# A change to a kernel

A Trainium2 kernel in raw Bass. Each change is traced through the code before it is run; then its result is given, and at the end why.

## The inputs

From the reference program:

~~~python
kernel_name = 'mk_cond_seq_d1_seqx_r4_7206e9'
~~~

The reference program's inputs, by name, type and shape:

~~~text
x: float32 [16, 256, 256]
cond_1024: float32 [16, 256]
L0_cond_W_ada: float32 [256, 256]
L0_cond_b_ada: float32 [256]
L0_cond_ln1_g: float32 [256]
L0_cond_ln1_b: float32 [256]
L0_cond_Wqkv: float32 [3072, 256]
L0_cond_qn_g: float32 [64]
L0_cond_qn_b: float32 [64]
L0_cond_kn_g: float32 [64]
L0_cond_kn_b: float32 [64]
L0_cond_Wout: float32 [256, 1024]
L0_cond_mlp_g: float32 [256]
L0_cond_mlp_b: float32 [256]
L0_cond_Wgate: float32 [8, 256]
L0_cond_fc1s: float32 [8, 1024, 256]
L0_cond_b1s: float32 [8, 1024]
L0_cond_fc2s: float32 [8, 256, 1024]
L0_cond_b2s: float32 [8, 256]
~~~

## The kernel

This version passes the check below. Parts that the changes do not touch are left out, as marked.

~~~python
import numpy as np
import concourse.bass as bass
from concourse import mybir
from contextlib import ExitStack
F32 = mybir.dt.float32
F32R = mybir.dt.float32r
BF16 = mybir.dt.bfloat16
I32 = mybir.dt.int32
U32 = mybir.dt.uint32
ALU = mybir.AluOpType
ACT = mybir.ActivationFunctionType
AX = mybir.AxisListType
P = 128
B, N, D = 16, 256, 256
H, HD = 16, 64
E, DD = 8, 1024
TOK = B * N
CAP = TOK // E
EPS = 1e-5
TT = N // P
DC = D // P
HC = DD // P
UNITS = H // 2
GU = UNITS // 2
GW = GU * 2 * HD
TILES = TOK // P
KT = CAP // P
ROW = D + E
BIG = 4096.0
BITS = 30
NEWTON = 3
FIRST_LOOPED, LAST_LOOPED = 2, B - 2
CHUNKS = {(7, 0): ("q", 0), (7, 1): ("k", 0), (0, 0): ("q", 1), (0, 1): ("k", 1), (1, 0): ("v", 0), (1, 1): ("v", 1),
          (3, 0): ("q", 0), (3, 1): ("k", 0), (4, 0): ("q", 1), (4, 1): ("k", 1), (5, 0): ("v", 0), (5, 1): ("v", 1)}
ODD_STEPS = (0, 1, 7)
def group_of(b, hp):
    return b * 2 + (3 if hp == 7 else 1 if hp in ODD_STEPS else 2)
def batch_slots(b):
    cur, nxt, prv = 0 <= b < B, b + 1 < B, 1 <= b <= B
    out = [(hp, pos, name, "act") for (hp, pos), (name, _) in CHUNKS.items() if (cur if hp < 2 else nxt)]
    if prv:
        out += [(0, 2, "wout", "dve"), (6, 0, "tokT", "act"), (6, 1, "gate", "dve")]
    if nxt:
        out += [(1, 2, "xT", "act")]
    return sorted(out)
# ... lines 46 to 48 left out
    def hit(kind, b, key):
        totals[kind] = totals.get(kind, 0) + 1
        table[kind, b, key] = totals[kind]
# ... lines 52 to 73 left out
COUNTS = make_counts()
def through(kind, b, key):
    if isinstance(b, int):
        return COUNTS[kind, b, key]
    first, second = COUNTS[kind, FIRST_LOOPED, key], COUNTS[kind, FIRST_LOOPED + 1, key]
    step = second - first
    assert COUNTS[kind, LAST_LOOPED, key] == first + step * (LAST_LOOPED - FIRST_LOOPED)
    return b * step + (first - step * FIRST_LOOPED)
def bank_free(b, key):
    bi = b if isinstance(b, int) else FIRST_LOOPED + 1
    if ("free", bi, key) not in COUNTS:
        return None
    who, count = COUNTS["free", bi, key]
    if isinstance(b, int):
        return who, count
    who1, c1 = COUNTS["free", bi + 1, key]
    who0, c0 = COUNTS["free", bi - 1, key]
    assert who0 == who1 == who and c1 - count == count - c0
    return who, b * (c1 - count) + (count - (c1 - count) * bi)
def slot_bank(b, key):
    return COUNTS["bank", b if isinstance(b, int) else FIRST_LOOPED, key]
class Need:
    def __init__(self, eng):
        self.eng = eng
    def __call__(self, sem, count):
        if isinstance(count, int) and count <= 0:
            return
        self.eng.wait_ge(sem, count)
def over_batches(eng, batch):
    batch(-1, cur=False, nxt=True, prv=False)
    batch(0, cur=True, nxt=True, prv=False)
    batch(1, cur=True, nxt=True, prv=True)
    with eng.Fori(FIRST_LOOPED, LAST_LOOPED + 1) as b:
        batch(b, cur=True, nxt=True, prv=True)
    batch(B - 1, cur=True, nxt=False, prv=True)
    batch(B, cur=False, nxt=False, prv=True)
def build(nc, x, condT, w_adaT, vecs, w_qkvT, w_outT, w_gateT, experts, b2s, consts, out):
    ctx = ExitStack()
    with ctx:
        place = [ctx]
        def sb(name, shape, dt=F32):
            return place[0].enter_context(nc.sbuf_tensor(name, shape, dt))
        def ps(name, shape):
            return ctx.enter_context(nc.psum_tensor(name, shape, F32))
        def sem(name):
            return ctx.enter_context(nc.semaphore(name))
        rows_dram = nc.dram_tensor("rows_dram", [TOK, ROW], F32, kind="Internal").ap()
        list_dram = nc.dram_tensor("list_dram", [E * CAP], F32, kind="Internal").ap()
        NV = vecs.shape[1]
        NCON = consts.shape[1]
        vec = sb("vec", [P, NV])
        con = sb("con", [P, NCON])
        LN1_G, LN1_B, B_ADA, MLP_G, MLP_B, GQ, BQ, GK, BK = 0, 2, 4, 6, 8, 10, 11, 12, 13
# ... lines 127 to 135 left out
        scope = ExitStack()
        place[0] = scope
# ... lines 138 to 157 left out
        NH = 4 * GU * 2
# ... lines 159 to 168 left out
        V = [sb(f"V{i}", [P, TT, GU * 256]) for i in range(2)]
# ... lines 170 to 185 left out
        place[0] = ctx
        NP = 2 * P
# ... lines 188 to 200 left out
        first4 = sb("first4", [P, 4])
        zeros = sb("zeros", [P, P])
        rank_a = sb("rank_a", [P, 2, P])
        rank_e = sb("rank_e", [P, 2, P])
        rank = sb("rank", [P, 2, P])
        rank_i = sb("rank_i", [P, TILES * E], I32)
        rank_hi = sb("rank_hi", [P, TILES * E], I32)
        rank_lo = sb("rank_lo", [P, TILES * E], I32)
        RA, RB = 32, 16
        one_a = sb("one_a", [P, TILES * E, RA], BF16)
        one_b = sb("one_b", [P, TILES * E, RB], BF16)
        val_b = sb("val_b", [P, TILES, 2, E // 4, 4 * RB], BF16)
        parts = sb("parts", [P, 2, 2, 4 * RB])
        index_a = sb("index_a", [P, 2, RB])
        lists = sb("lists", [E * KT, P])
        index = sb("index", [P, E * KT], I32)
        FC = DC * DD + HC * D + HC
        fcw = [sb(f"fcw{i}", [P, FC]) for i in range(2)]
        b2_sb = sb("b2_sb", [P, E, D])
        got = [sb(f"got{i}", [P, KT, ROW]) for i in range(2)]
        gT = sb("gT", [P, DC, CAP])
        yT = sb("yT", [P, HC, CAP])
        ysum = sb("ysum", [P, 2, D])
        yout = [sb(f"yout{i}", [P, KT, D]) for i in range(2)]
        pq = ps("pq", [P, 512])
        ch = [ps(f"ch{i}", [P, 512]) for i in range(2)]
        mx = ps("mx", [P, 1024])
        sc = ps("sc", [P, 1024])
        av = ps("av", [P, 512])
        con_in = sem("con_in")
        w_in = sem("w_in")
# ... lines 232 to 273 left out
        class Chain:
            def __init__(self, eng, semaphore, base=0):
                self.eng, self.sem, self.base, self.n = eng, semaphore, base, 0
            def count(self):
                return self.base + self.n
            def base_loop(self, base):
                self.kept, self.base = self.base, self.base + base
            def base_end(self, base):
                self.base = self.kept + base
            def __call__(self, ins):
                self.n += 1
                ins.then_inc(self.sem, 1)
                self.eng.wait_ge(self.sem, self.count())
        logits_ready = sem("logits_ready")
        exp_done = sem("exp_done")
# ... lines 289 to 301 left out
        list_in = sem("list_in")
        lists_transposed = sem("lists_transposed")
        index_ready = sem("index_ready")
        b2_in = sem("b2_in")
        fc_in = [sem(f"fc_in{i}") for i in range(2)]
        gathered = [sem(f"gathered{i}") for i in range(2)]
        scattered = sem("scattered")
        g_transposed = sem("g_transposed")
        gT_ready = sem("gT_ready")
        fc1_done = sem("fc1_done")
        gelu_done = sem("gelu_done")
        fc2_done = sem("fc2_done")
        fc2_read = sem("fc2_read")
        y_ready = sem("y_ready")
        block = ctx.enter_context(nc.Block())
        def wraw(c, v):
            if v == 0:
                return qn[c][:, :, :].rearrange("p a n -> p (a n)")
            return V[c][:, 0, :]
        def over_experts(eng, expert):
            with eng.Fori(0, E // 2 - 1) as i:
                expert(i * 2, 0, False)
                expert(i * 2 + 1, 1, False)
            expert(E - 2, 0, False)
            expert(E - 1, 1, True)
        def phase23_sync(sp):
            need = Need(sp)
            sp.wait_ge(logits_ready, 1)
            sp.dma_start(b2_sb[:, :, :].rearrange("p e d -> p (e d)"),
                         b2s.rearrange("(o e) d -> o (e d)", o=1).to_broadcast([P, E * D])).then_inc(b2_in, 16)
            def load(e, par):
                src = experts[e] if isinstance(e, int) else experts[bass.ds(e, 1)].rearrange("o p n -> p (o n)")
                sp.dma_start(fcw[par][:, :], src).then_inc(fc_in[par], 16)
            load(0, 0)
            load(1, 1)
            sp.wait_ge(gates_ready, 1)
            sp.dma_start(rows_dram[:, D:ROW].rearrange("(t p) e -> p t e", p=P), gates[:, :, :]).then_inc(gates_out, 16)
            sp.wait_ge(index_a_ready, 1)
            sp.dma_start(list_dram.rearrange("(h q b) -> q h b", h=2, b=RB), index_a[:, :, :]).then_inc(list_out, 16)
            sp.wait_ge(list_out, 16)
            sp.dma_start(lists[:, :], list_dram.rearrange("(m p) -> m p", p=P)).then_inc(list_in, 16)
            def expert(e, par, last):
                need(fc2_done, (e + 1) * KT)
                load(e + 2, par)
            with sp.Fori(0, E // 2 - 1) as i:
                expert(i * 2, 0, False)
                expert(i * 2 + 1, 1, False)
        def phase23_pool(pool):
            pool.wait_ge(index_ready, 1)
            pool.wait_ge(gates_out, 16)
            pool.wait_ge(row_out, B * 16)
            pool.wait_ge(tok_out, B * 16)
            def gather(e):
                par = e % 2
                if e >= 2:
                    pool.wait_ge(y_ready, e - 1)
                for k in range(KT):
                    nc.gpsimd.indirect_dma_start(
                        out=got[par][:, k, :], out_offset=None, in_=rows_dram,
                        in_offset=bass.IndirectOffsetOnAxis(ap=index[:, e * KT + k:e * KT + k + 1].bitcast(U32), axis=0),
                        compute_op=ALU.bypass).then_inc(gathered[par], 16)
            gather(0)
            gather(1)
            for e in range(E):
                pool.wait_ge(y_ready, e + 1)
                if e >= 1:
                    pool.wait_ge(scattered, 16 * KT * e)
                for k in range(KT):
                    nc.gpsimd.indirect_dma_start(
                        out=out.rearrange("b n d -> (b n) d"),
                        out_offset=bass.IndirectOffsetOnAxis(ap=index[:, e * KT + k:e * KT + k + 1].bitcast(U32), axis=0),
                        in_=yout[e % 2][:, k, :], in_offset=None,
                        compute_op=ALU.add).then_inc(scattered, 16)
                if e + 2 < E:
                    gather(e + 2)
            pool.wait_ge(scattered, 16 * KT * E)
        def phase23_scalar(act):
            act.wait_ge(logits_ready, 1)
            nc.scalar.activation(gates[:, :, :], gates[:, :, :], ACT.Exp).then_inc(exp_done, 1)
            def expert(e, par, last):
                act.wait_ge(g_transposed, e + 1)
                for c in range(DC):
                    ins = nc.scalar.activation(gT[:, c, :], mx[:, c * CAP:(c + 1) * CAP], ACT.Identity,
                                               bias=vec[:, MLP_B + c:MLP_B + c + 1], scale=vec[:, MLP_G + c:MLP_G + c + 1])
                ins.then_inc(gT_ready, 1)
                for hc in range(HC):
                    act.wait_ge(fc1_done, e * HC + hc + 1)
                    nc.scalar.activation(yT[:, hc, :], ch[hc % 2][:, :], ACT.Gelu_apprx_tanh,
                                         bias=fcw[par][:, FC - HC + hc:FC - HC + hc + 1]).then_inc(gelu_done, 1)
            over_experts(act, expert)
        def phase23_tensor(pe):
            pe.wait_ge(gates_ready, 1)
            for blk in range(2):
                ins = nc.tensor.transpose(mx[:, blk * P:(blk + 1) * P],
                                          gates[:, blk * 16:(blk + 1) * 16, :].rearrange("p t e -> p (t e)"), ident)
            ins.then_inc(gates_transposed, 1)
            with pe.Fori(0, BITS) as i:
                pe.wait_ge(counted_ready, i + 1)
                nc.tensor.matmul(av[:, 0:1], same_b[:, :], cnt[:, :], start=True, stop=True).then_inc(totals_ready, 1)
            pe.wait_ge(n4_ready, 1)
            nc.tensor.matmul(av[:, 4:8], earlier_tile, n4[:, :], start=True, stop=False)
            nc.tensor.matmul(av[:, 4:8], same_expert, d4[:, :], start=False, stop=True).then_inc(firsts_ready, 1)
            pe.wait_ge(rank_ready, 1)
            for blk in range(2):
                ins = nc.tensor.transpose(mx[:, 512 + blk * P:512 + (blk + 1) * P], rank[:, blk, :], ident)
            ins.then_inc(rank_transposed, 1)
            pe.wait_ge(hot_ready, 1)
            for t in range(TILES):
                for h in range(2):
                    ins = nc.tensor.matmul(ch[h][:, 0:P], one_a[:, t * E + 4 * h:t * E + 4 * h + 4, :].rearrange("p e a -> p (e a)"),
                                           val_b[:, t, :, h, :], start=(t == 0), stop=(t == TILES - 1))
            ins.then_inc(lists_ready, 1)
            pe.wait_ge(list_in, 16)
            nc.tensor.transpose(pq[:, 0:E * KT], lists[:, :], ident[0:E * KT, 0:E * KT]).then_inc(lists_transposed, 1)
            pe.wait_ge(gathered[0], 16 * KT)
            for c in range(DC):
                for k in range(KT):
                    ins = nc.tensor.transpose(mx[:, c * CAP + k * P:c * CAP + (k + 1) * P], got[0][:, k, c * P:(c + 1) * P], ident)
            ins.then_inc(g_transposed, 1)
            def expert(e, par, last, turn):
                w1 = fcw[par][:, 0:DC * DD].rearrange("p (c h) -> p c h", c=DC)
                w2 = fcw[par][:, DC * DD:DC * DD + HC * D].rearrange("p (c d) -> p c d", c=HC)
                pe.wait_ge(fc_in[par], (turn + 1) * 16)
                pe.wait_ge(gT_ready, e + 1)
                for hc in range(HC):
                    if not (isinstance(e, int) and e == 0 and hc < 2):
                        if hc < 2 and par == 0:
                            pe.wait_ge(gelu_done, e * HC)
                        else:
                            pe.wait_ge(gelu_done, e * HC + hc - 1)
                    for c in range(DC):
                        ins = nc.tensor.matmul(ch[hc % 2][:, :], w1[:, c, hc * P:(hc + 1) * P], gT[:, c, :], start=(c == 0), stop=(c == DC - 1))
                    ins.then_inc(fc1_done, 1)
                if not last:
                    pe.wait_ge(gathered[1 - par], (turn + 1 + par) * (16 * KT))
                    for c in range(DC):
                        for k in range(KT):
                            ins = nc.tensor.transpose(mx[:, c * CAP + k * P:c * CAP + (k + 1) * P], got[1 - par][:, k, c * P:(c + 1) * P], ident)
                    ins.then_inc(g_transposed, 1)
                pe.wait_ge(gelu_done, (e + 1) * HC)
                for k in range(KT):
                    bank = (av, pq)[k % 2]
                    if k < 2:
                        if not (isinstance(e, int) and e == 0):
                            pe.wait_ge(fc2_read, e * KT + k - 1)
                    else:
                        pe.wait_ge(fc2_read, e * KT + k - 1)
                    for hc in range(HC):
                        ins = nc.tensor.matmul(bank[:, 0:D], yT[:, hc, k * P:(k + 1) * P], w2[:, hc, :], start=(hc == 0), stop=(hc == HC - 1))
                    ins.then_inc(fc2_done, 1)
            expert(0, 0, False, 0)
            expert(1, 1, False, 0)
            with pe.Fori(1, E // 2 - 1) as i:
                expert(i * 2, 0, False, i)
                expert(i * 2 + 1, 1, False, i)
            expert(E - 2, 0, False, E // 2 - 1)
            expert(E - 1, 1, True, E // 2 - 1)
        def phase23_vector(dve, chain):
            need = Need(dve)
            V_ = nc.vector
            dve.wait_ge(dve_read, 2 * B)
            chain(V_.tensor_reduce(top[:, :], logit[:, :, :], AX.X, ALU.max))
            top3 = top[:, :].rearrange("p (t o) -> p t o", o=1).to_broadcast([P, TILES, E])
            V_.tensor_tensor(gates[:, :, :], logit[:, :, :], top3, ALU.subtract).then_inc(logits_ready, 1)
            dve.wait_ge(exp_done, 1)
            chain(V_.tensor_reduce(top[:, :], gates[:, :, :], AX.X, ALU.add))
            chain(V_.reciprocal(top[:, :], top[:, :]))
            V_.tensor_tensor(gates[:, :, :], gates[:, :, :], top3, ALU.mult).then_inc(gates_ready, 1)
            V_.memset(zeros[:, :], 0.0)
            V_.memset(d4[:, :], 0.0)
# ... lines 472 to 476 left out
            with dve.Fori(0, BITS) as i:
                chain.base_loop(i * 4)
                chain(V_.tensor_tensor(trial[:, :], thr[:, :], bit[:, :], ALU.bitwise_or))
                V_.tensor_scalar(hit[:, :], gT_[:, :, :].rearrange("p b t -> p (b t)"), trial[:, :].bitcast(F32), 0.0,
                                 ALU.is_ge, ALU.add, accum_out=cnt[:, :]).then_inc(counted_ready, 1)
                chain(V_.tensor_scalar(bit[:, :], bit[:, :], 1, None, ALU.logical_shift_right))
                dve.wait_ge(totals_ready, i + 1)
# ... lines 484 to 507 left out
            chain(V_.tensor_scalar(above[:, :, :], above[:, :, :], -BIG, BIG, ALU.mult, ALU.add))
            V_.tensor_tensor(rank[:, :, :], rank_a[:, :, :], above[:, :, :], ALU.add).then_inc(rank_ready, 1)
            dve.wait_ge(rank_transposed, 1)
            chain(V_.tensor_copy(rank_i[:, :], mx[:, 512:512 + NP]))
            V_.tensor_scalar(rank_hi[:, :], rank_i[:, :], 4, None, ALU.logical_shift_right)
            chain(V_.tensor_scalar(rank_lo[:, :], rank_i[:, :], RB - 1, None, ALU.bitwise_and))
            TE = TILES * E
            def spread(ap, k):
                return ap.rearrange("p (n o) -> p n o", o=1).to_broadcast([P, TE, k])
            def ramp(k):
                return iota32[:, 0:k].rearrange("p (o k) -> p o k", o=1).to_broadcast([P, TE, k])
# ... lines 519 to 522 left out
            V_.tensor_tensor(val_b[:, :, 1, :, :].rearrange("p t h c -> p t (h c)") if False else val_b[:, :, 1, :, :], hot,
                             tileno.rearrange("p (t o q) -> p t o q", o=1, q=1).to_broadcast([P, TILES, 2, 4 * RB]), ALU.mult).then_inc(hot_ready, 1)
            dve.wait_ge(lists_ready, 1)
            for h in range(2):
                ins = V_.tensor_copy(parts[:, h, :, :].rearrange("p v c -> p (v c)"), ch[h][:, 0:P])
            chain(ins)
            for h in range(2):
                for e in range(4):
                    q = slice(32 * e, 32 * e + 32)
                    ins = V_.scalar_tensor_tensor(index_a[q, h, :], parts[q, h, 1, e * RB:(e + 1) * RB], float(P),
                                                  parts[q, h, 0, e * RB:(e + 1) * RB], ALU.mult, ALU.add)
            ins.then_inc(index_a_ready, 1)
            dve.wait_ge(lists_transposed, 1)
            V_.tensor_copy(index[:, :], pq[:, 0:E * KT]).then_inc(index_ready, 1)
            dve.wait_ge(b2_in, 16)
            def expert(e, par, last):
                for k in range(KT):
                    dve.wait_ge(fc2_done, e * KT + k + 1)
                    if k == 0 and not (isinstance(e, int) and e < 2):
                        dve.wait_ge(scattered, (e - 1) * (16 * KT))
                    b2 = (b2_sb[:, e, :] if isinstance(e, int) else
                          b2_sb[:, :, :].rearrange("p e d -> p (e d)")[:, bass.ds(e * D, D)])
                    w = (got[par][:, k, D + e:D + e + 1] if isinstance(e, int) else got[par][:, k, bass.ds(e + D, 1)])
                    ins = V_.tensor_tensor(ysum[:, k % 2, :], (av, pq)[k % 2][:, 0:D], b2, ALU.add)
                    ins.then_inc(fc2_read, 1)
                    dve.wait_ge(fc2_read, e * KT + k + 1)
                    ins = V_.tensor_scalar(yout[par][:, k, :], ysum[:, k % 2, :], w, None, ALU.mult)
                ins.then_inc(y_ready, 1)
            expert(0, 0, False)
            expert(1, 1, False)
            with dve.Fori(1, E // 2) as i:
                expert(i * 2, 0, False)
                expert(i * 2 + 1, 1, False)
        POOL_CHUNKS = 2
        def times_rstd(eng, par, c):
            r = rstd[par][:, c * 8:(c + 1) * 8].rearrange("p (h o) -> p h o", o=1).to_broadcast([P, 8, HD])
            return eng.tensor_tensor(qn[par][:, c, :].rearrange("p (h d) -> p h d", d=HD),
                                     raw[:, c, :].rearrange("p (h d) -> p h d", d=HD), r, ALU.mult)
        def sync_batch(sp):
            need = Need(sp)
            def batch(b, cur, nxt, prv):
                if nxt:
                    need(xh_ready, b + 1)
                    sp.dma_start(x_sb[:, :, :], x[bass.ds(b + 1, 1)].rearrange("o (t p) d -> p (o t) d", p=P)
                                 if not isinstance(b, int) else x[b + 1].rearrange("(t p) d -> p t d", p=P)).then_inc(x_in, 16)
                if prv:
                    need(dve_read, through("dve", b, (0, 2)))
                    dst = (out[bass.ds(b - 1, 1)].rearrange("o (t p) d -> p (o t) d", p=P)
                           if not isinstance(b, int) else out[b - 1].rearrange("(t p) d -> p t d", p=P))
                    sp.dma_start(dst, tok[:, :, :]).then_inc(tok_out, 16)
                if cur:
                    src = (x[bass.ds(b, 1)].rearrange("o (t p) d -> p (o t) d", p=P)
                           if not isinstance(b, int) else x[b].rearrange("(t p) d -> p t d", p=P))
                    sp.dma_start(xr_sb[:, :, :], src).then_inc(xr_in, 16)
                if prv:
                    need(xh2_ready, b)
                    r = (rows_dram[bass.ds((b - 1) * N, N)] if not isinstance(b, int)
                         else rows_dram[(b - 1) * N:b * N])
                    sp.dma_start(r[:, 0:D].rearrange("(t p) d -> p t d", p=P), xh2[:, :, :]).then_inc(row_out, 16)
            return batch
        @block.sync
        def _(sp):
            sp.dma_start(con[:, :], consts).then_inc(con_in, 16)
            sp.dma_start(vec[:, :], vecs).then_inc(con_in, 16)
            sp.dma_start(condT_sb[:, :, :], condT).then_inc(con_in, 16)
            sp.dma_start(wada_sb[:, :, :], w_adaT).then_inc(con_in, 16)
            for c in range(DC):
                sp.dma_start(wraw(c, 0), w_qkvT[:, c, 0:2048]).then_inc(w_in, 16)
                sp.dma_start(wraw(c, 1), w_qkvT[:, c, 2048:3072]).then_inc(w_in, 16)
            sp.dma_start(wo_sb[:, :, :], w_outT).then_inc(wsmall_in, 16)
            sp.dma_start(wg_sb[:, :, :], w_gateT).then_inc(wsmall_in, 16)
            over_batches(sp, sync_batch(sp))
            phase23_sync(sp)
        @block.gpsimd
        def _(pool):
            need = Need(pool)
            for i in range(2):
                nc.gpsimd.memset(q_hi[i][:, :, :].bitcast(F32), 0.0).then_inc(pads_ready, 1)
                nc.gpsimd.memset(q_lo[i][:, :, :].bitcast(F32), 0.0).then_inc(pads_ready, 1)
            pool.wait_ge(w_ready, 1)
            for i in range(2):
                for jt in range(TT):
                    ones = V[i][:, jt, :].rearrange("p (u c) -> p u c", c=256)[:, :, HD:HD + 128]
                    nc.gpsimd.memset(ones, 1.0).then_inc(pads_ready, 1)
            pool.wait_ge(wsmall_in, 32)
            nc.gpsimd.tensor_copy(wo_hi[:, :, :], wo_sb[:, :, :]).then_inc(wo_ready, 1)
            pool.wait_ge(wo_ready, 1)
            nc.gpsimd.tensor_tensor(wo_lo[:, :, :], wo_sb[:, :, :], wo_hi[:, :, :].bitcast(F32), ALU.subtract).then_inc(wo_ready, 1)
            def batch(b, cur, nxt, prv):
                def normalise(hp, c):
                    par = 1 if hp == 0 else 0
                    g = b * 2 + (1 if hp == 0 else 2)
                    if c == 0:
                        need(rstd_ready, through("newton", b, hp))
                        need(qk_transposed, (g - 1) * GU)
                    ins = times_rstd(nc.gpsimd, par, c)
                    if c == POOL_CHUNKS - 1:
                        ins.then_inc(qn_pool_ready, 1)
                for hp in range(UNITS):
                    u = b * UNITS + hp
                    par = (hp + 1) % 2
                    if (cur and nxt) or (cur and hp < UNITS - 1) or (nxt and hp == UNITS - 1):
                        need(qk_evacuated, u + 2)
                        need(scored, u)
                        f, lo, hi = qkT[par], q_lo[par], q_hi[par]
                        nc.gpsimd.tensor_tensor(k_lo[par][:, :], f[:, N:2 * N], k_hi[par][:, :].bitcast(F32), ALU.subtract).then_inc(k_split, 1)
                        nc.gpsimd.tensor_tensor(lo[0:64, 0, :], f[0:64, 0:N], hi[0:64, 0, :].bitcast(F32), ALU.subtract)
                        need(k_split, u + 2)
                        nc.gpsimd.tensor_tensor(lo[64:128, 1, :], f[64:128, 0:N], hi[64:128, 1, :].bitcast(F32), ALU.subtract).then_inc(lo_ready, 1)
                        need(lo_ready, u + 2)
                        nc.gpsimd.tensor_tensor(held_p[:, 3:4], partno, partno, ALU.add)
                    if (cur and hp > 0) or (hp == 0 and prv):
                        pair = (hp - 1) % UNITS
                        need(normed, u)
                        nc.gpsimd.tensor_tensor(o_lo[:, pair, :], oT[(hp - 1) % 2][:, :], o_hi[:, pair, :].bitcast(F32), ALU.subtract).then_inc(o_split, 1)
                    if hp in (0, 1) and cur:
                        normalise(0, hp)
                    if hp in (4, 5) and nxt:
                        normalise(4, hp - 4)
            over_batches(pool, batch)
            phase23_pool(pool)
        @block.scalar
        def _(act):
            need = Need(act)
            act.wait_ge(con_in, 64)
            nc.scalar.activation(sig[:, :, :], condT_sb[:, :, :], ACT.Tanh, scale=0.5).then_inc(tanh_done, 1)
            def chunk(b, hp, pos):
                key = (hp, pos)
# ... lines 651 to 654 left out
                if name != "v":
# ... lines 656 to 658 left out
                    need(chunk_summed, through("chunk", b, key) - 2)
                    nc.scalar.activation(sq[c % 2][:, :], bank[:, :], ACT.Square).then_inc(act_read, 1)
                else:
                    need(attended, (g - 1) * GU)
                    dst = V[1 if hp in ODD_STEPS else 0][:, t, :].rearrange("p (u a c) -> p u a c", u=GU, a=4)
                    src = bank[:, :].rearrange("p (u a c) -> p u a c", u=GU, a=2)
                    nc.scalar.activation(dst[:, :, 0:4:3, :], src, ACT.Copy).then_inc(act_read, 1)
            def batch(b, cur, nxt, prv):
                for hp in range(UNITS):
# ... lines 668 to 716 left out
        def rsqrt(chain, n, dst):
            v, y, a = var[:, 0:n], ny[:, 0:n], na[:, 0:n]
            half = var_half[:, 0:n]
            chain(nc.vector.tensor_scalar(half, v.bitcast(I32), 1, None, ALU.logical_shift_right))
            chain(nc.vector.tensor_scalar(y.bitcast(I32), half, -1.0, float(0x5F3759DF), ALU.mult, ALU.add))
            for r in range(NEWTON):
                chain(nc.vector.scalar_tensor_tensor(a, y, -0.5, y, ALU.mult, ALU.mult))
                chain(nc.vector.tensor_tensor(a, a, v, ALU.mult))
                if r < NEWTON - 1:
                    chain(nc.vector.scalar_tensor_tensor(y, a, 1.5, y, ALU.add, ALU.mult))
                else:
                    nc.vector.scalar_tensor_tensor(dst[:, 0:n], a, 1.5, y, ALU.add, ALU.mult).then_inc(rstd_ready, 1)
        @block.vector
        def _(dve):
# ... lines 731 to 756 left out
            ins.then_inc(w_ready, 1)
            def row_stats(rows, at):
                for t in range(TT):
                    ins = nc.vector.bn_stats(bn[:, at + t, :], rows[:, t, :])
                ins.then_inc(dve_step, 1)
                chain.n += 1
                dve.wait_ge(dve_step, chain.count())
                nc.vector.memset(held_v[:, :], 0.0)
                for t in range(TT):
                    ins = nc.vector.bn_aggr(mv[:, at + t, :], bn[:, at + t, :])
                chain(ins)
            def head_sums(b, hp, pos):
                name, t = CHUNKS[hp, pos]
                c = 2 * t + pos
                need(act_read, through("act", b, (hp, pos)))
                nc.vector.tensor_reduce(ssum[:, c * 8:(c + 1) * 8],
                                        sq[c % 2][:, :].rearrange("p (h d) -> p h d", d=HD), AX.X, ALU.add).then_inc(chunk_summed, 1)
            def batch(b, cur, nxt, prv):
                for hp in range(UNITS):
                    u = b * UNITS + hp
                    if hp == 1 and prv:
# ... lines 778 to 781 left out
                        nc.vector.tensor_tensor(tok[:, :, :].rearrange("p t d -> p (t d)"), ch[slot_bank(b, (0, 2))][:, :],
                                                xr_sb[:, :, :].rearrange("p t d -> p (t d)"), ALU.add).then_inc(dve_read, 1)
                    if hp == 2 and nxt:
                        need(act_read, through("act", b, (1, 2)))
                        chain(nc.vector.tensor_copy(hT_hi[:, :, :], hT[:, :, :]))
                        nc.vector.tensor_tensor(hT_lo[:, :, :], hT[:, :, :], hT_hi[:, :, :].bitcast(F32), ALU.subtract).then_inc(hT_split, 1)
                    if hp == 1 and nxt:
                        need(rstd_ready, through("newton", b, 0))
# ... lines 790 to 795 left out
                    if (cur and hp > 0) or (hp == 0 and prv):
# ... lines 797 to 801 left out
                        nc.vector.tensor_tensor(o[0:64, :], av[0:64, 0:N], rec[0:64, :], ALU.mult)
                        nc.vector.tensor_tensor(o[64:128, :], av[64:128, N:2 * N], rec[64:128, :], ALU.mult).then_inc(divided, 1)
                        need(divided, u)
                        if hp == 1 and prv:
# ... lines 806 to 813 left out
                    if hp == 6 and prv:
                        need(slot_filled, through("slot", b, (6, 1)))
                        dst = (logit[:, (b - 1) * TT:b * TT, :].rearrange("p t e -> p (t e)") if isinstance(b, int)
                               else logit[:, :, :].rearrange("p t e -> p (t e)")[:, bass.ds((b - 1) * TT * E, TT * E)])
                        nc.vector.tensor_copy(dst, ch[slot_bank(b, (6, 1))][:, 0:TT * E]).then_inc(dve_read, 1)
                    if (cur and nxt) or (cur and hp < UNITS - 1) or (nxt and hp == UNITS - 1):
                        need(pre_scored, u + 2)
# ... lines 821 to 852 left out
            def counted(b, cur, nxt, prv):
                before = chain.n
                if not isinstance(b, int):
                    chain.base = (b - FIRST_LOOPED) * per
                batch(b, cur, nxt, prv)
                if not isinstance(b, int):
                    assert chain.n - before == per, chain.n - before
                    chain.base = per * (LAST_LOOPED - FIRST_LOOPED)
            over_batches(dve, counted)
            phase23_vector(dve, chain)
        def three_passes(psum, l_hi, l_lo, r_hi, r_lo, first, last):
            nc.tensor.matmul(psum, l_lo, r_hi, start=first, stop=False)
            nc.tensor.matmul(psum, l_hi, r_lo, start=False, stop=False)
            return nc.tensor.matmul(psum, l_hi, r_hi, start=False, stop=last)
        @block.tensor
        def _(pe):
            need = Need(pe)
            pe.wait_ge(con_in, 64)
            pe.wait_ge(silu_ready, 1)
            for mc in range(DC):
                for c in range(DC):
                    ins = nc.tensor.matmul(av[:, mc * B:(mc + 1) * B], wada_sb[:, c, mc * P:(mc + 1) * P], silu[:, c, :],
                                           start=(c == 0), stop=(c == DC - 1))
            ins.then_inc(shift_done, 1)
            pe.wait_ge(consts_ready, 2)
            def take_bank(b, key):
                free = bank_free(b, key)
                if free:
                    need(free_sem[free[0]], free[1])
                return ch[slot_bank(b, key)]
            def chunk(b, hp, pos):
                bank = take_bank(b, (hp, pos))
                name, t = CHUNKS[hp, pos]
                if pos == 0:
                    need(hT_split, b + 1 if hp < 2 else b + 2)
                if isinstance(b, int) and b < 0 and hp == 3 and pos == 0:
                    need(w_ready, 1)
                col = "qkv".index(name) * H * HD + (GW if hp in ODD_STEPS else 0)
                for c in range(DC):
                    ins = three_passes(bank[:, :], hT_hi[:, c, t * P:(t + 1) * P], hT_lo[:, c, t * P:(t + 1) * P],
                                       w_hi[:, c, col:col + GW], w_lo[:, c, col:col + GW], c == 0, c == DC - 1)
                ins.then_inc(slot_filled, 1)
            def transposed(bank, rows):
                for c in range(DC):
                    for t in range(TT):
                        ins = nc.tensor.transpose(bank[:, c * N + t * P:c * N + (t + 1) * P], rows[:, t, c * P:(c + 1) * P], ident)
                ins.then_inc(slot_filled, 1)
# ... lines 900 to 987 left out
def kernel(**inputs):
# ... lines 989 to 991 left out
    def by_partition(w):
        return np.ascontiguousarray(w.reshape(-1, P, w.shape[-1]).transpose(1, 0, 2))
    def columns(v):
        return v.reshape(-1, P).T
# ... lines 996 to 1000 left out
    b1 = a["b1s"].reshape(E, HC, P).transpose(0, 2, 1)
# ... lines 1002 to 1018 left out
    aps = [nc.dram_tensor(k, v.shape, F32, kind="ExternalInput").ap() for k, v in arrays.items()]
    out = nc.dram_tensor("out", (B, N, D), F32, kind="ExternalOutput").ap()
# ... lines 1021 to 1024 left out
~~~

## The check

Each version is built for the chip and then run in the instruction-level simulator with its race detector on. The run must end, and the outputs must be finite and agree with the reference within bounds. A version can fail by a data race, a semaphore race, a deadlock, NaN or inf, wrong values, a read of memory that it has not written, or a refusal by the build. The simulator fills memory that was never written with NaN and refuses most reads of bytes that still belong to an earlier tile.

## Change 1, to the kernel above

~~~diff
--- before.py
+++ after.py
@@ -207,19 +207,32 @@
         rank_hi = sb("rank_hi", [P, TILES * E], I32)
         rank_lo = sb("rank_lo", [P, TILES * E], I32)
         RA, RB = 32, 16
+        index_a = sb("index_a", [P, 2, RB])
+        lists = sb("lists", [E * KT, P])
+        index = sb("index", [P, E * KT], I32)
+        W1, W2 = DC * DD, HC * D
+        fcw = [sb(f"fcw{i}", [P, W1 + W2]) for i in range(2)]
+        b1_sb = sb("b1_sb", [P, E, HC])
+        w1_hi = sb("w1_hi", [P, DC, DD], F32R)
+        w1_lo = sb("w1_lo", [P, DC, DD], F32R)
+        w2_hi = [sb(f"w2_hi{i}", [P, HC, D], F32R) for i in range(2)]
+        w2_lo = [sb(f"w2_lo{i}", [P, HC, D], F32R) for i in range(2)]
+        b2_sb = sb("b2_sb", [P, E, D])
+        got = [sb(f"got{i}", [P, KT, ROW]) for i in range(2)]
+        gT = sb("gT", [P, DC, CAP])
+        gT_hi = sb("gT_hi", [P, DC, CAP], F32R)
+        gT_lo = sb("gT_lo", [P, DC, CAP], F32R)
+        yT = sb("yT", [P, 2, CAP])
+        scope = ExitStack()
+        place[0] = scope
         one_a = sb("one_a", [P, TILES * E, RA], BF16)
         one_b = sb("one_b", [P, TILES * E, RB], BF16)
         val_b = sb("val_b", [P, TILES, 2, E // 4, 4 * RB], BF16)
         parts = sb("parts", [P, 2, 2, 4 * RB])
-        index_a = sb("index_a", [P, 2, RB])
-        lists = sb("lists", [E * KT, P])
-        index = sb("index", [P, E * KT], I32)
-        FC = DC * DD + HC * D + HC
-        fcw = [sb(f"fcw{i}", [P, FC]) for i in range(2)]
-        b2_sb = sb("b2_sb", [P, E, D])
-        got = [sb(f"got{i}", [P, KT, ROW]) for i in range(2)]
-        gT = sb("gT", [P, DC, CAP])
-        yT = sb("yT", [P, HC, CAP])
+        scope.close()
+        place[0] = ctx
+        yT_hi = sb("yT_hi", [P, HC, CAP], F32R)
+        yT_lo = sb("yT_lo", [P, HC, CAP], F32R)
         ysum = sb("ysum", [P, 2, D])
         yout = [sb(f"yout{i}", [P, KT, D]) for i in range(2)]
         pq = ps("pq", [P, 512])
@@ -308,6 +321,14 @@
         scattered = sem("scattered")
         g_transposed = sem("g_transposed")
         gT_ready = sem("gT_ready")
+        b1_in = sem("b1_in")
+        gT_lo_ready = sem("gT_lo_ready")
+        w1_hi_ready = sem("w1_hi_ready")
+        w1_lo_ready = sem("w1_lo_ready")
+        w2_hi_ready = sem("w2_hi_ready")
+        w2_lo_ready = sem("w2_lo_ready")
+        y_split = sem("y_split")
+        y_hi_ready = sem("y_hi_ready")
         fc1_done = sem("fc1_done")
         gelu_done = sem("gelu_done")
         fc2_done = sem("fc2_done")
@@ -318,12 +339,27 @@
             if v == 0:
                 return qn[c][:, :, :].rearrange("p a n -> p (a n)")
             return V[c][:, 0, :]
+        def three_passes(psum, l_hi, l_lo, r_hi, r_lo, first, last):
+            nc.tensor.matmul(psum, l_lo, r_hi, start=first, stop=False)
+            nc.tensor.matmul(psum, l_hi, r_lo, start=False, stop=False)
+            return nc.tensor.matmul(psum, l_hi, r_hi, start=False, stop=last)
+        fc2_bank = (sc[:, 0:D], sc[:, 512:512 + D], av[:, 0:D], pq[:, 0:D])
         def over_experts(eng, expert):
-            with eng.Fori(0, E // 2 - 1) as i:
-                expert(i * 2, 0, False)
-                expert(i * 2 + 1, 1, False)
-            expert(E - 2, 0, False)
-            expert(E - 1, 1, True)
+            expert(0, 0, 0)
+            expert(1, 0, 1)
+            with eng.Fori(1, E // 2 - 1) as i:
+                expert(i * 2, i, 0)
+                expert(i * 2 + 1, i, 1)
+            expert(E - 2, E // 2 - 1, 0)
+            expert(E - 1, E // 2 - 1, 1)
+        def is_last(e):
+            return isinstance(e, int) and e == E - 1
+        def next_pair(pair, par):
+            return pair + 1 if par else pair
+        def raw_w(par):
+            return fcw[par][:, 0:W1], fcw[par][:, W1:W1 + W2]
+        def flat(t):
+            return t[:, :, :].rearrange("p a n -> p (a n)")
         def phase23_sync(sp):
             need = Need(sp)
             sp.wait_ge(logits_ready, 1)
@@ -331,22 +367,28 @@
                          b2s.rearrange("(o e) d -> o (e d)", o=1).to_broadcast([P, E * D])).then_inc(b2_in, 16)
             def load(e, par):
                 src = experts[e] if isinstance(e, int) else experts[bass.ds(e, 1)].rearrange("o p n -> p (o n)")
-                sp.dma_start(fcw[par][:, :], src).then_inc(fc_in[par], 16)
+                sp.dma_start(fcw[par][:, :], src[:, 0:W1 + W2]).then_inc(fc_in[par], 16)
             load(0, 0)
             load(1, 1)
+            sp.dma_start(b1_sb[:, :, :], experts[:, :, W1 + W2:W1 + W2 + HC].rearrange("e p n -> p e n")).then_inc(b1_in, 16)
             sp.wait_ge(gates_ready, 1)
             sp.dma_start(rows_dram[:, D:ROW].rearrange("(t p) e -> p t e", p=P), gates[:, :, :]).then_inc(gates_out, 16)
             sp.wait_ge(index_a_ready, 1)
             sp.dma_start(list_dram.rearrange("(h q b) -> q h b", h=2, b=RB), index_a[:, :, :]).then_inc(list_out, 16)
             sp.wait_ge(list_out, 16)
             sp.dma_start(lists[:, :], list_dram.rearrange("(m p) -> m p", p=P)).then_inc(list_in, 16)
-            def expert(e, par, last):
-                need(fc2_done, (e + 1) * KT)
+            def expert(e, par):
+                need(w2_lo_ready, e + 1)
                 load(e + 2, par)
             with sp.Fori(0, E // 2 - 1) as i:
-                expert(i * 2, 0, False)
-                expert(i * 2 + 1, 1, False)
+                expert(i * 2, 0)
+                expert(i * 2 + 1, 1)
         def phase23_pool(pool):
+            w1, w2 = raw_w(0)
+            pool.wait_ge(w1_hi_ready, 1)
+            nc.gpsimd.tensor_tensor(flat(w1_lo), w1, flat(w1_hi).bitcast(F32), ALU.subtract).then_inc(w1_lo_ready, 1)
+            pool.wait_ge(w2_hi_ready, 1)
+            nc.gpsimd.tensor_tensor(flat(w2_lo[0]), w2, flat(w2_hi[0]).bitcast(F32), ALU.subtract).then_inc(w2_lo_ready, 1)
             pool.wait_ge(index_ready, 1)
             pool.wait_ge(gates_out, 16)
             pool.wait_ge(row_out, B * 16)
@@ -354,7 +396,7 @@
             def gather(e):
                 par = e % 2
                 if e >= 2:
-                    pool.wait_ge(y_ready, e - 1)
+                    pool.wait_ge(y_ready, (e - 1) * KT)
                 for k in range(KT):
                     nc.gpsimd.indirect_dma_start(
                         out=got[par][:, k, :], out_offset=None, in_=rows_dram,
@@ -363,10 +405,10 @@
             gather(0)
             gather(1)
             for e in range(E):
-                pool.wait_ge(y_ready, e + 1)
                 if e >= 1:
                     pool.wait_ge(scattered, 16 * KT * e)
                 for k in range(KT):
+                    pool.wait_ge(y_ready, e * KT + k + 1)
                     nc.gpsimd.indirect_dma_start(
                         out=out.rearrange("b n d -> (b n) d"),
                         out_offset=bass.IndirectOffsetOnAxis(ap=index[:, e * KT + k:e * KT + k + 1].bitcast(U32), axis=0),
@@ -378,16 +420,35 @@
         def phase23_scalar(act):
             act.wait_ge(logits_ready, 1)
             nc.scalar.activation(gates[:, :, :], gates[:, :, :], ACT.Exp).then_inc(exp_done, 1)
-            def expert(e, par, last):
+            def split_w1(pair, par):
+                act.wait_ge(fc_in[par], (pair + 1) * 16)
+                nc.scalar.activation(flat(w1_hi), raw_w(par)[0], ACT.Copy).then_inc(w1_hi_ready, 1)
+            def split_w2(par):
+                nc.scalar.activation(flat(w2_hi[par]), raw_w(par)[1], ACT.Copy).then_inc(w2_hi_ready, 1)
+            def tokens(e):
                 act.wait_ge(g_transposed, e + 1)
-                for c in range(DC):
-                    ins = nc.scalar.activation(gT[:, c, :], mx[:, c * CAP:(c + 1) * CAP], ACT.Identity,
-                                               bias=vec[:, MLP_B + c:MLP_B + c + 1], scale=vec[:, MLP_G + c:MLP_G + c + 1])
+                if not (isinstance(e, int) and e == 0):
+                    act.wait_ge(gT_lo_ready, e)
+                for dst in (gT_hi, gT):
+                    for c in range(DC):
+                        ins = nc.scalar.activation(dst[:, c, :], mx[:, c * CAP:(c + 1) * CAP], ACT.Identity,
+                                                   bias=vec[:, MLP_B + c:MLP_B + c + 1], scale=vec[:, MLP_G + c:MLP_G + c + 1])
                 ins.then_inc(gT_ready, 1)
+            split_w1(0, 0)
+            split_w2(0)
+            tokens(0)
+            act.wait_ge(b1_in, 16)
+            def expert(e, pair, par):
                 for hc in range(HC):
                     act.wait_ge(fc1_done, e * HC + hc + 1)
-                    nc.scalar.activation(yT[:, hc, :], ch[hc % 2][:, :], ACT.Gelu_apprx_tanh,
-                                         bias=fcw[par][:, FC - HC + hc:FC - HC + hc + 1]).then_inc(gelu_done, 1)
+                    if not (isinstance(e, int) and e == 0 and hc < 2):
+                        act.wait_ge(y_split, e * HC + hc - 1)
+                    b1 = (b1_sb[:, e, hc:hc + 1] if isinstance(e, int) else flat(b1_sb)[:, bass.ds(e * HC + hc, 1)])
+                    nc.scalar.activation(yT[:, hc % 2, :], ch[hc % 2][:, :], ACT.Gelu_apprx_tanh, bias=b1).then_inc(gelu_done, 1)
+                if not is_last(e):
+                    split_w1(next_pair(pair, par), 1 - par)
+                    tokens(e + 1)
+                    split_w2(1 - par)
             over_experts(act, expert)
         def phase23_tensor(pe):
             pe.wait_ge(gates_ready, 1)
@@ -418,44 +479,38 @@
                 for k in range(KT):
                     ins = nc.tensor.transpose(mx[:, c * CAP + k * P:c * CAP + (k + 1) * P], got[0][:, k, c * P:(c + 1) * P], ident)
             ins.then_inc(g_transposed, 1)
-            def expert(e, par, last, turn):
-                w1 = fcw[par][:, 0:DC * DD].rearrange("p (c h) -> p c h", c=DC)
-                w2 = fcw[par][:, DC * DD:DC * DD + HC * D].rearrange("p (c d) -> p c d", c=HC)
-                pe.wait_ge(fc_in[par], (turn + 1) * 16)
+            def expert(e, pair, par):
+                pe.wait_ge(w1_hi_ready, e + 1)
+                pe.wait_ge(w1_lo_ready, e + 1)
                 pe.wait_ge(gT_ready, e + 1)
+                pe.wait_ge(gT_lo_ready, e + 1)
                 for hc in range(HC):
                     if not (isinstance(e, int) and e == 0 and hc < 2):
-                        if hc < 2 and par == 0:
-                            pe.wait_ge(gelu_done, e * HC)
-                        else:
-                            pe.wait_ge(gelu_done, e * HC + hc - 1)
+                        pe.wait_ge(gelu_done, e * HC + hc - 1)
                     for c in range(DC):
-                        ins = nc.tensor.matmul(ch[hc % 2][:, :], w1[:, c, hc * P:(hc + 1) * P], gT[:, c, :], start=(c == 0), stop=(c == DC - 1))
+                        cols = slice(hc * P, (hc + 1) * P)
+                        ins = three_passes(ch[hc % 2][:, :], w1_hi[:, c, cols], w1_lo[:, c, cols], gT_hi[:, c, :], gT_lo[:, c, :],
+                                           c == 0, c == DC - 1)
                     ins.then_inc(fc1_done, 1)
-                if not last:
-                    pe.wait_ge(gathered[1 - par], (turn + 1 + par) * (16 * KT))
+                if not is_last(e):
+                    pe.wait_ge(gathered[1 - par], (next_pair(pair, par) + 1) * (16 * KT))
                     for c in range(DC):
                         for k in range(KT):
                             ins = nc.tensor.transpose(mx[:, c * CAP + k * P:c * CAP + (k + 1) * P], got[1 - par][:, k, c * P:(c + 1) * P], ident)
                     ins.then_inc(g_transposed, 1)
-                pe.wait_ge(gelu_done, (e + 1) * HC)
+                pe.wait_ge(w2_hi_ready, e + 1)
+                pe.wait_ge(w2_lo_ready, e + 1)
                 for k in range(KT):
-                    bank = (av, pq)[k % 2]
-                    if k < 2:
-                        if not (isinstance(e, int) and e == 0):
-                            pe.wait_ge(fc2_read, e * KT + k - 1)
-                    else:
-                        pe.wait_ge(fc2_read, e * KT + k - 1)
+                    if not (isinstance(e, int) and e == 0):
+                        pe.wait_ge(fc2_read, (e - 1) * KT + k + 1)
                     for hc in range(HC):
-                        ins = nc.tensor.matmul(bank[:, 0:D], yT[:, hc, k * P:(k + 1) * P], w2[:, hc, :], start=(hc == 0), stop=(hc == HC - 1))
+                        if k == 0:
+                            pe.wait_ge(y_split, e * HC + hc + 1)
+                        rows = slice(k * P, (k + 1) * P)
+                        ins = three_passes(fc2_bank[k], yT_hi[:, hc, rows], yT_lo[:, hc, rows], w2_hi[par][:, hc, :], w2_lo[par][:, hc, :],
+                                           hc == 0, hc == HC - 1)
                     ins.then_inc(fc2_done, 1)
-            expert(0, 0, False, 0)
-            expert(1, 1, False, 0)
-            with pe.Fori(1, E // 2 - 1) as i:
-                expert(i * 2, 0, False, i)
-                expert(i * 2 + 1, 1, False, i)
-            expert(E - 2, 0, False, E // 2 - 1)
-            expert(E - 1, 1, True, E // 2 - 1)
+            over_experts(pe, expert)
         def phase23_vector(dve, chain):
             need = Need(dve)
             V_ = nc.vector
@@ -535,24 +590,34 @@
             dve.wait_ge(lists_transposed, 1)
             V_.tensor_copy(index[:, :], pq[:, 0:E * KT]).then_inc(index_ready, 1)
             dve.wait_ge(b2_in, 16)
-            def expert(e, par, last):
+            def low_part(lo, full, hi, ready):
+                V_.tensor_tensor(lo, full, hi.bitcast(F32), ALU.subtract).then_inc(ready, 1)
+            dve.wait_ge(gT_ready, 1)
+            low_part(flat(gT_lo), flat(gT), flat(gT_hi), gT_lo_ready)
+            def expert(e, pair, par):
+                for hc in range(HC):
+                    dve.wait_ge(gelu_done, e * HC + hc + 1)
+                    V_.tensor_copy(yT_hi[:, hc, :], yT[:, hc % 2, :]).then_inc(y_hi_ready, 1)
+                    dve.wait_ge(y_hi_ready, e * HC + hc + 1)
+                    low_part(yT_lo[:, hc, :], yT[:, hc % 2, :], yT_hi[:, hc, :], y_split)
+                if not is_last(e):
+                    w1, w2 = raw_w(1 - par)
+                    dve.wait_ge(w1_hi_ready, e + 2)
+                    low_part(flat(w1_lo), w1, flat(w1_hi), w1_lo_ready)
+                    dve.wait_ge(gT_ready, e + 2)
+                    low_part(flat(gT_lo), flat(gT), flat(gT_hi), gT_lo_ready)
+                    dve.wait_ge(w2_hi_ready, e + 2)
+                    low_part(flat(w2_lo[1 - par]), w2, flat(w2_hi[1 - par]), w2_lo_ready)
                 for k in range(KT):
                     dve.wait_ge(fc2_done, e * KT + k + 1)
                     if k == 0 and not (isinstance(e, int) and e < 2):
                         dve.wait_ge(scattered, (e - 1) * (16 * KT))
-                    b2 = (b2_sb[:, e, :] if isinstance(e, int) else
-                          b2_sb[:, :, :].rearrange("p e d -> p (e d)")[:, bass.ds(e * D, D)])
+                    b2 = b2_sb[:, e, :] if isinstance(e, int) else flat(b2_sb)[:, bass.ds(e * D, D)]
                     w = (got[par][:, k, D + e:D + e + 1] if isinstance(e, int) else got[par][:, k, bass.ds(e + D, 1)])
-                    ins = V_.tensor_tensor(ysum[:, k % 2, :], (av, pq)[k % 2][:, 0:D], b2, ALU.add)
-                    ins.then_inc(fc2_read, 1)
+                    V_.tensor_tensor(ysum[:, k % 2, :], fc2_bank[k], b2, ALU.add).then_inc(fc2_read, 1)
                     dve.wait_ge(fc2_read, e * KT + k + 1)
-                    ins = V_.tensor_scalar(yout[par][:, k, :], ysum[:, k % 2, :], w, None, ALU.mult)
-                ins.then_inc(y_ready, 1)
-            expert(0, 0, False)
-            expert(1, 1, False)
-            with dve.Fori(1, E // 2) as i:
-                expert(i * 2, 0, False)
-                expert(i * 2 + 1, 1, False)
+                    V_.tensor_scalar(yout[par][:, k, :], ysum[:, k % 2, :], w, None, ALU.mult).then_inc(y_ready, 1)
+            over_experts(dve, expert)
         POOL_CHUNKS = 2
         def times_rstd(eng, par, c):
             r = rstd[par][:, c * 8:(c + 1) * 8].rearrange("p (h o) -> p h o", o=1).to_broadcast([P, 8, HD])
@@ -860,10 +925,6 @@
                     chain.base = per * (LAST_LOOPED - FIRST_LOOPED)
             over_batches(dve, counted)
             phase23_vector(dve, chain)
-        def three_passes(psum, l_hi, l_lo, r_hi, r_lo, first, last):
-            nc.tensor.matmul(psum, l_lo, r_hi, start=first, stop=False)
-            nc.tensor.matmul(psum, l_hi, r_lo, start=False, stop=False)
-            return nc.tensor.matmul(psum, l_hi, r_hi, start=False, stop=last)
         @block.tensor
         def _(pe):
             need = Need(pe)
~~~

### Trace

1. The diff, in order.
- Allocations: `index_a`, `lists` and `index` move up. `fcw` loses the bias columns. New buffers are `b1_sb`, `w1_hi/lo`, `w2_hi/lo[2]`, `gT_hi/lo`; `yT` shrinks to two slots. `one_a`, `one_b`, `val_b`, `parts` enter a closed scope, and `yT_hi`, `yT_lo`, `ysum`, `yout` follow.
- Eight semaphores are added. `three_passes` moves up. `fc2_bank` names two `sc` banks, `av` and `pq`. `over_experts` peels experts 0 and 1.
- Sync: shorter `fcw` loads, a `b1_sb` load, reload gated by `w2_lo_ready`.
- Pool: the first `w1_lo` and `w2_lo`; `y_ready` counts per k.
- Scalar: `split_w1`, `split_w2`, `tokens`, Gelu into `yT[:, hc % 2, :]`.
- Tensor: three passes in both layers and new waits.
- Vector: low parts, `y_split`, four-bank evacuation.

2. Space. W1 = 2048 and W2 = 2048, so `fcw` is 32 KiB for both. The w1 pair is 16 KiB and the w2 pairs 32 KiB. `b2_sb` is 8, `got` 8.25, the three gT buffers 12, `yT` 4, and the small ones about 1 KiB. The closed scope holds 16 + 8 + 16 + 1 = 41 KiB; its successors hold 32 + 2 + 8 = 42 KiB. That is about 155 KiB. The rank buffers add about 6.5 KiB. Lines 127 to 135 and 188 to 200 are left out, so the exact total cannot be formed, but the Trainium skill's SBUF page gives about 208 KiB usable. No tight total is visible.

3. Do `yT_hi` and `yT_lo` overwrite live list data? PE reads `one_a` and `val_b` up to `ins.then_inc(lists_ready, 1)`. DVE waits for it, reads `parts`, and increments `index_a_ready`. It then waits `lists_transposed`, which follows the list DMAs that follow `index_a_ready`. The first `yT_hi` write comes after `gelu_done` 1, and `yout` later still. The readers have finished.

4. Could phase 1 data be overlaid too early? `fcw` now starts about 41 KiB lower, and `w1_hi` is written after `fc_in`. The last `xh2` and `tok` output DMAs are only waited for by Pool, through `row_out` and `tok_out`. Whether those buffers lie in the first scope, and at which offsets, is in left-out lines. The high-address additions (`yT_hi` and later) come after the gathers, hence after those waits. The low region stays unknown.

5. Expert indices. `over_experts` runs 0, 1, then i = 1, 2 for 2 to 5, then 6, 7. Sync's `Fori(0, 3)` loads 2 to 7. Scalar's waits for e = 0 call `split_w1(0, 1)` with `fc_in[1] >= 16`; for e = 1, `split_w1(1, 0)` with `fc_in[0] >= 32`; for e = 6, pair 3 and parity 1 give 64, the fourth load. PE's gather waits are 64 on `gathered[1]` at e = 0, 128 on `gathered[0]` at e = 1, and 256 on `gathered[1]` at e = 6. All match.

6. Is raw `fcw` overwritten early? Load 2 waits `w2_lo_ready >= 1`. Pool's w2 subtraction follows its w1 subtraction and follows `w2_hi_ready`, so both ACT reads are over. For e = 3 the count 4 comes from DVE in expert 2, after its w1 subtraction. Since expert 0's bias now lives in `b1_sb`, Gelu needs no `fcw`, and `act.wait_ge(b1_in, 16)` precedes it.

7. `w1_hi` and `w1_lo` are single. ACT rewrites `w1_hi` after Gelu hc 7 of e, hence after `fc1_done` (e + 1) * 8: every fc1 matmul of e is finished. DVE rewrites `w1_lo` only after `w1_hi_ready` e + 2. PE's next fc1 waits for both counts at e + 2. `gT_hi` is rewritten under the same order. `gT` also needs its DVE reader: `tokens(e + 1)` waits `gT_lo_ready` e + 1, given in the previous expert. Closed by `act.wait_ge(gT_lo_ready, e)`.

8. w2 slots: at e = 2, ACT and DVE fill parity 1, last read by fc2 of expert 1. PE issues that before fc1 of expert 2, and the TensorE page says matmuls complete in program order; Gelu 7 of expert 2 implies it is complete.

9. The `yT` ring. For e = 0, hc = 2, ACT waits `y_split >= 1`: DVE has split hc 0. For e = 3, hc = 0 it waits 23, the split of expert 2's hc 6, which used slot 0. PE waits `y_split` e * 8 + hc + 1 at k = 0, and later k values inherit it. Next-expert writes of `yT_hi` follow DVE's wait for `fc2_done` e * 4 + 4, so all fc2 readers are over. The RAW hazard on `yT_hi` is covered by `y_hi_ready`.

10. PSUM. `pq` 1, `ch` 2, `mx` 2, `sc` 2, `av` 1 make 8 banks; `sc[:, 512:512 + D]` starts the second bank. PE waits `(e - 1) * KT + k + 1`, exactly the previous read of bank k. For `ch`, e = 1, hc = 0 waits `gelu_done >= 7`, the read of hc 6 in bank 0; hc = 1 waits 8. `mx` is transposed again only after `gT_ready` e + 1, when ACT has read it twice. Each group has its bank to itself.

11. Deadlock? In expert e, DVE waits `gT_ready` e + 2 before evacuating fc2(e). That needs gather(e + 1), which Pool issues in iteration e - 1 after `y_ready` e * 4, given by DVE in expert e - 1. PE's transposes for e + 1 precede fc2(e). ACT's load for e + 1 needs `w2_lo_ready` e, already given. Pool's two first subtractions need only ACT's first splits, before `tokens(0)`. No cycle closes.

12. Two engines increment `w1_lo_ready` and `w2_lo_ready`. Can the wait for 1 be met by DVE? For w1, DVE's increment follows `gelu_done` 8, fc1(0), and PE's wait for Pool's count 1: ordered. For w2, DVE waits `w2_hi_ready >= 2`; ACT reaches that after `tokens(1)`, after `gathered[1]`, whose DMA Pool issues behind its w2 subtraction. This rests on Pool's queue: the Trainium skill's GPSIMD page warns that consecutive Pool instructions are no barrier between cores, and does not state that a gather's issue waits for an earlier elementwise completion. In time, two gathers of four indirect DMAs plus the routing phase lie between. A residual semaphore-race risk remains, not a certain one.

13. Legality. Pool touches only SBUF. F32R outputs are written by ACT, DVE and Pool, and read as F32 through `bitcast(F32)`. Dynamic `b1` is a [P, 1] operand. The b1 DMA moves 128 * 8 short runs, far below 65,535. `scattered` waits keep their meaning, and Pool's per-k `y_ready` follows each `yout` write.

14. Weighing: no printed line gives a certain fault. First in risk is the two-writer `w2_lo_ready`, then the shifted overlay of step 4. The riskiest new access is the yT ring, closed by `act.wait_ge(y_split, e * HC + hc - 1)`. The forecast is a pass.

Verdict before the run: it passes the check (chance of passing: 74 in 100).

### Result

The version failed with a semaphore race.

~~~text
SemaphoreRace: DVE (I-3170) increments semaphore 174:w2_lo_ready from 1 to 2 and is not ordered after SP (I-6921)'s wait for it >= 1, which can be met by Pool (I-565) (incremented it to 1) and also by this update: on hardware the wait may pass after either.
~~~

## Trying a fix

Step 12 found this: DVE (I-3170) raises w2_lo_ready from 1 to 2 without being ordered after SP (I-6921)'s wait for >= 1 or after Pool (I-565)'s increment to 1. DVE must wait for Pool's count once, before its first w2 split; w1_lo_ready is already ordered.

~~~diff
--- before.py
+++ after.py
@@ -594,4 +594,5 @@
                 V_.tensor_tensor(lo, full, hi.bitcast(F32), ALU.subtract).then_inc(ready, 1)
             dve.wait_ge(gT_ready, 1)
+            dve.wait_ge(w2_lo_ready, 1)
             low_part(flat(gT_lo), flat(gT), flat(gT_hi), gT_lo_ready)
             def expert(e, pair, par):
~~~

Only Pool can supply count 1 while DVE stands at the new wait, so every DVE increment of w2_lo_ready follows the increment that SP and PE count. Pool's subtraction needs only ACT's splits of expert 0, which precede tokens(0) and need nothing from DVE here, so no deadlock arises. No counts or buffers change. The main remaining risk is a later race, or an overlay in left-out allocations, that this message hid. Chance of passing: 86 in 100.

The patched version passed the check.

The run confirms that one DVE wait is enough; the patched version was not run on a chip. The missing order against SP's wait was named by the message: step 12 did not name SP and held only that a residual risk remained. The patch cures the fault. SP's wait and PE's for expert 0 are both covered, though no run tested PE's alone. DVE now stands before its first `gT_lo` split and expert 0's `yT` splits until Pool has finished, which gives up that overlap. The wait could stand just before the w2 `low_part` in expert 0.

## Why change 1 failed

For a wait for at least a count, an increment that the wait did not count is safe when it is ordered after the wait, and also when it is ordered after the increments that the wait counted. The second writer here had neither order. Its conditions, `gelu_done` 8, `w2_hi_ready` 2 and `gT_ready` 2, come from work that needs nothing SP does after its wait. Nor does any of them wait for Pool's w2 subtraction to complete: `gather(1)` is only issued behind it.

Before the change SP waited on `fc2_done`, which PE alone increments. PE's `pe.wait_ge(w2_lo_ready, e + 1)` at e = 0 had the same gap (not run alone).

Chip harm is unclear. If Pool's increment always lands first, a count of 2 still proves it finished. If it landed later, `load(2, 0)` could overwrite `fcw[0]` under Pool's read.

The trace in hindsight. Step 12 asked the right question and found the weak edge, but weighed it wrongly. For w1 it had a real edge: DVE's increment follows PE's wait. For w2 it asked whether DVE's increment follows Pool's, which would also have been enough, and the passing run of the patched version bears that out. The only link it had was the issue of gathers behind an elementwise instruction, and it saw that issue is not completion. "Residual" was therefore the wrong weight: the edge is missing however many gathers lie between.

Step 6 met SP's wait for 1 and checked only what that count protects, not who else could supply it. Step 14's "no printed line gives a certain fault" is false, though it ranked this semaphore first in risk.

To carry over. When a change lets a second engine increment a semaphore, take every wait on the earlier count, on every waiting engine, and find an edge to the second engine's increment, either from that wait or from the completion of the increments it counts; a DMA merely issued behind the first writer is no such edge.
